# A change to a kernel

A Trainium2 kernel in raw Bass. Each change is traced through the code before it is run; then its result is given, and at the end why.

## The inputs

From the reference program:

~~~python
kernel_name = 'mk_flamingo_gated_d2_seqx_r8_9a874c'
~~~

The reference program's inputs, by name, type and shape:

~~~text
x: float32 [16, 64, 256]
ctx_512: float32 [16, 64, 64]
g_xattn: float32 [2]
g_ffn: float32 [2]
L0_ffn_wq_gate: int32 [704, 256]
L0_ffn_s_gate: float32 [704]
L0_ffn_wq_up: int32 [704, 256]
L0_ffn_s_up: float32 [704]
L0_ffn_wq_down: int32 [256, 704]
L0_ffn_s_down: float32 [256]
L1_xattn_Wc: float32 [256, 256]
L1_xattn_bc: float32 [256]
L1_ffn_gate_w: float32 [32, 256]
L1_ffn_w_gate_proj: float32 [32, 96, 256]
L1_ffn_w_up_proj: float32 [32, 96, 256]
L1_ffn_w_down_proj: float32 [32, 256, 96]
~~~

## The kernel

This version passes the check below. Parts that the changes do not touch are left out, as marked.

~~~python
from contextlib import ExitStack
import concourse.bass as bass
from concourse import mybir
ALU = mybir.AluOpType
ACT = mybir.ActivationFunctionType
AX = mybir.AxisListType
F32 = mybir.dt.float32
F32R = mybir.dt.float32r
I32 = mybir.dt.int32
P = 128
DM = 256
KC = DM // P
TT = 8
TOK = TT * P
HT = TT // 2
BATCH = 16
SEQ = 64
KEYS = 64
G = 4
BLK = 512
EXPERTS = 32
INNER = 96
TOPK = 8
EPQ = 4
CPQ = EPQ * INNER // P
QUADS = EXPERTS // EPQ
WPACK = 3 * DM
# ... lines 28 to 31 left out
MC = EXPERTS * INNER // P
NEG = -3.0e38
VW = 72
VPAD = 80
RING = 3
WHOLE = 3
SLOTS = 6
WRAW = 3
QP = 4
QT = TT // QP
QTOK = TOK // QP
PASS = tuple((q * F0, (q + 1) * F0) for q in range(QP)) + tuple((QP * F0 + h * MC, QP * F0 + (h + 1) * MC)
                                                              for h in range(2))
MOE0 = QP * F0
STEPS = MOE0 + 2 * MC
LOADS = F0 + 2 * MC
GB, UB, MASK = 0, 1, 7
# ... lines 49 to 55 stand in the diff
WARM = (12, 4, 6, 4)
BESIDE = {0: (((0, 15),), ((0, 16),)), 1: (((0, 17),), ()), 2: (((0, 18),), ((0, 19),)), 3: (((0, 20),), ()),
          4: (((0, 21),), ()), 5: (((0, 22),), ()),
          6: (((0, 23),), ((0, 24),)), 7: (((0, 25),), ()), 8: (((0, 26),), ((0, 27),)), 9: (((0, 28),), ()),
          10: (((0, 29),), ()), 11: (((0, 30),), ()),
          12: (((0, 31),), ((0, 32),)), 13: (((0, 33),), ((0, 34),)), 14: (((1, 0),), ((0, 35),)),
          15: (((1, 1),), ((1, 2), (0, 36))), 16: (((1, 3),), ((1, 4), (0, 37))),
          17: (((1, 5),), ((1, 6), (0, 38))), 18: (((1, 7),), ((1, 8),)), 19: (((1, 9),), ((1, 10),)),
          20: (((1, 11),), ()), 21: (((1, 12),), ()), 22: (((1, 13),), ((1, 14),))}
# ... lines 65 to 67 left out
BACK_AT = {7: 0, 13: 1, 19: 2, 25: 3}
# ... lines 69 to 76 left out
def moved(layer, t):
    at = [k for k in range(WHOLE, TT) if k % RING == t % RING]
    if layer == 0:
        return 16 * 16 * (at.index(t) + 1)
    slot = (TT + t) % RING
    below = [k for k in range(WHOLE, TT) if k % RING == slot]
    return 16 * 16 * len(below) + 16 * 8 * (at.index(t) + 1)
def pass_of(s):
    return next(p for p, (a, b) in enumerate(PASS) if a <= s < b)
def first(s):
    return s == PASS[pass_of(s)][0]
def last(s):
    return s + 1 == PASS[pass_of(s)][1]
def tokens(p):
    return slice(p * QTOK, (p + 1) * QTOK) if p < QP else slice((p - QP) * BLK, (p - QP + 1) * BLK)
def tiles(p):
    return range(p * QT, (p + 1) * QT) if p < QP else range((p - QP) * HT, (p - QP + 1) * HT)
def backs(p):
    return p * QT if p < QP else TT + (p - QP) * HT
def width(s):
    return QTOK if s < MOE0 else BLK
def quad(s):
    return (s - PASS[pass_of(s)][0]) // CPQ
class Chain:
    def __init__(self, eng, sem):
        self.eng, self.sem, self.n = eng, sem, 0
# ... lines 103 to 106 left out
    def wait(self, value=None):
# ... lines 108 to 111 left out
class Attention:
    def __init__(self, layer, kv_heads, vbd, sb, sem):
        self.layer, self.hk = layer, kv_heads
        self.d = DM // G // kv_heads
# ... lines 116 to 143 left out
        self.x_done = sem(n + "x_done")
# ... lines 145 to 158 left out
    def values_of(self, pair, b):
        at = (pair * BATCH + b) * VW
        return self.vbd[:, at:at + VW]
# ... lines 162 to 182 left out
    def x_bank(self, t):
        if self.layer == 0:
            return DB[0][0] if t < X_TWO else MB
# ... lines 186 to 190 left out
class Feed:
    def __init__(self, sem):
# ... lines 193 to 195 left out
        self.wh_ready = sem(n + "wh_ready")
        self.w_split = sem(n + "w_split")
        self.g_done = sem(n + "g_done")
        self.u_done = sem(n + "u_done")
        self.s_ready = sem(n + "s_ready")
        self.sg_done = sem(n + "sg_done")
        self.m_done = sem(n + "m_done")
        self.h_full = sem(n + "h_full")
# ... lines 204 to 212 stand in the diff
        self.gw_split = sem("r_gw_split")
        self.logits_done = sem("r_logits_done")
        self.d_ready = sem("r_d_ready")
        self.e_ready = sem("r_e_ready")
        self.w_ready = sem("r_w_ready")
        self.wt_done = sem("r_wt_done")
        self.wt_hi = sem("r_wt_hi")
        self.wt_lo = sem("r_wt_lo")
        self.wt_zero = sem("r_wt_zero")
        self.sel_loaded = sem("r_sel_loaded")
        self.sel_ready = sem("r_sel_ready")
        self.spread_done = sem("r_spread_done")
        self.chain = sem("r_chain")
def build(nc, x_in, ctx_t, ctx_in, g_xattn, g_ffn, w0, s_gate, s_up, s_down, wc_t, bc, gate_t, w1, ident_in,
          kmask0, kmask1, sel_in, out):
    with ExitStack() as stack:
        def sb(name, shape, dt=F32):
            return stack.enter_context(nc.sbuf_tensor(name, shape, dt))
        def sem(name):
            return stack.enter_context(nc.semaphore(name))
# ... lines 233 to 235 left out
        A = [Attention(0, 8, vbd0, sb, sem), Attention(1, 4, vbd1, sb, sem)]
        F = Feed(sem)
        R = Route(sem)
        x = sb("x", [P, TT, DM])
        ident = sb("ident", [P, P])
        ctx_k = sb("ctx_k", [P, BATCH, KEYS])
        khl = sb("khl", [P, BATCH, 2, KEYS], F32R)
        kh, kl = khl[:, :, 0], khl[:, :, 1]
        ctx_v = sb("ctx_v", [P, BATCH, 64])
        tg = sb("tg", [P, 4])
        sg = sb("sg", [P, F0])
# ... lines 247 to 254 stand in the diff
        gwh = sb("gwh", [P, KC, EXPERTS], F32R)
        gwl = sb("gwl", [P, KC, EXPERTS], F32R)
        neghalf = sb("neghalf", [P, TT])
        one = sb("one", [P, 1])
        stats = sb("stats", [P, TT, 6])
        mv = sb("mv", [P, TT, 2])
        ve = sb("ve", [P, TT])
        rstd = sb("rstd", [P, TT])
        nmr = sb("nmr", [P, TT])
        xn = sb("xn", [P, DM])
# ... lines 265 to 269 left out
        xm = sb("xm", [P, DM])
        xb = sb("xb", [P, 2, DM])
# ... lines 272 to 278 left out
        yt = sb("yt", [P, 2, DM])
        yts = sb("yts", [P, KC, P])
        xh = sb("xh", [P, KC, TOK], F32R)
        xl = sb("xl", [P, KC, TOK], F32R)
# ... lines 283 to 285 left out
        wh = sb("wh", [P, SLOTS, WPACK], F32R)
        wl = sb("wl", [P, SLOTS, WPACK], F32R)
# ... lines 288 to 290 left out
        hh = sb("hh", [P, 2, BLK], F32R)
        hl = sb("hl", [P, 2, BLK], F32R)
        ot = sb("ot", [P, KC, BLK])
# ... lines 294 to 298 left out
        sel_raw = ot[:].rearrange("p k n -> p (k n)")
        sel = sb("sel", [P, QUADS * P], F32R)
        wts = sb("wts", [P, 2, BLK], F32R)
        bank = [stack.enter_context(nc.psum_tensor(f"bank{i}", [P, 512], F32)) for i in range(8)]
# ... lines 303 to 308 left out
        w_const = sem("w_const")
        neg_ready = sem("neg_ready")
        tanh_ready = sem("tanh_ready")
        kh_ready = sem("kh_ready")
        kl_ready = sem("kl_ready")
        k_moved = [sem(f"k_moved{i}") for i in range(RING)]
        v_zeroed = [sem("v_zeroed0"), sem("v_zeroed1")]
        k0_ready = sem("k0_ready")
# ... lines 317 to 323 stand in the diff
            b = slice(2 * t, 2 * t + 2)
            shape = [P, 2, a.hk, KEYS]
            part = khl[:, :, r].bitcast(F32)
            slot = (a.layer * TT + t) % RING
            return ops.tensor_tensor(kbd[:, slot, :, r, 0:a.ns].rearrange("p b (h t) -> p b h t", t=KEYS),
                                     part[:, b, :].unsqueeze(2).to_broadcast(shape),
                                     a.kmask[:].unsqueeze(1).unsqueeze(3).to_broadcast(shape), ALU.mult
                                     ).then_inc(ready, 1)
        def value_ones(eng, ops, a):
            for e in range(2):
                ops.memset(a.diagonal(slice(64 * e, 64 * e + 64), 64 + e, 2, 1), 1.0).then_inc(a.ones_ready, 1)
                eng.wait_ge(a.ones_ready, e + 1)
        @block.sync
        def _(sp):
# ... lines 338 to 344 left out
            sp.dma_start(ident[:], ident_in).then_inc(i_loaded, 16)
            for dst, src in ((tg[:, 0:2], g_xattn), (tg[:, 2:4], g_ffn)):
                sp.dma_start(dst, src.rearrange("(a n) -> a n", a=1).to_broadcast([P, 2])).then_inc(g_loaded, 16)
# ... lines 348 to 353 left out
            def move_keys(a, t):
# ... lines 355 to 358 left out
                for h in range(a.hk):
                    for c in range(2):
                        row = slice(64 * c + h * a.d, 64 * c + (h + 1) * a.d)
                        sp.dma_start(kbd[row, slot, :, :, h * KEYS:(h + 1) * KEYS].rearrange("p b r t -> p (b r) t").bitcast(F32),
                                     khl[row, 2 * t:2 * t + 2].rearrange("p b r t -> p (b r) t").bitcast(F32)
                                     ).then_inc(k_moved[slot], 16)
            def load(i):
                if i >= WRAW:
                    sp.wait_ge(F.wf_ready if i - WRAW < F0 else F.w_split, i - WRAW + 1)
                dst, src = (wrawi, w0[i:i + 1]) if i < F0 else (wraw, w1[(i - F0) % MC:(i - F0) % MC + 1])
                sp.dma_start(dst[:, i % WRAW, :], src.rearrange("a p n -> (a p) n")).then_inc(F.w_loaded[i % WRAW], 16)
# ... lines 370 to 376 stand in the diff
                sp.dma_start(dst, src).then_inc(w_const, 16)
            sp.dma_start(sel_raw, sel_in).then_inc(R.sel_loaded, 16)
            def store(t0, t1):
                for t in range(t0, t1):
                    sp.wait_ge(F.x_done, TT + t + 1)
                    sp.dma_start(out_v[:, t, :], x[:, t, :]).then_inc(stored, 16)
            for i in range(2, LOADS):
                if i == LOADS - MC + 12:
# ... lines 385 to 396 left out
        def _(pool):
            ops = nc.gpsimd
            def power(a, t0, t1):
                pool.wait_ge(a.var_ready, t1)
                ops.tensor_scalar(ve[:, t0:t1].unsqueeze(2), mv[:, t0:t1, 1:2], EPS, None, ALU.add
                                  ).then_inc(a.eps_ready, t1 - t0)
                pool.wait_ge(a.eps_ready, t1)
                ops.tensor_tensor(rstd[:, t0:t1], ve[:, t0:t1], neghalf[:, 0:t1 - t0], ALU.pow
                                  ).then_inc(a.pow_ready, t1 - t0)
                pool.wait_ge(a.pow_ready, t1)
                for t in range(t0, t1):
                    ops.tensor_scalar(nmr[:, t:t + 1], mv[:, t, 0:1], rstd[:, t:t + 1], -1.0, ALU.mult, ALU.mult
                                      ).then_inc(a.rstd_ready, 1)
            def power2(a, t):
# ... lines 411 to 415 left out
                ops.tensor_scalar(ve2[:], mv2[:, 1:2], EPS, None, ALU.add).then_inc(a.eps2_ready, 1)
# ... lines 417 to 419 left out
                ops.tensor_scalar(nmr2[:], mv2[:, 0:1], rstd2[:], -1.0, ALU.mult, ALU.mult
                                  ).then_inc(a.rstd2_ready, 1)
            def q_split(a, t):
                src = xn[:].rearrange("p (g d) -> p g d", g=G)
# ... lines 424 to 428 left out
                ops.tensor_tensor(qs[:, :, 0, :], src, one[:].unsqueeze(2).to_broadcast([P, G, 64]), ALU.mult
                                  ).then_inc(a.qh_ready, 1)
                pool.wait_ge(a.qh_ready, t + 1)
                ops.tensor_tensor(qs[:, :, 1, :], src, qs[:, :, 0, :].bitcast(F32), ALU.subtract
# ... lines 433 to 444 left out
            def w_float(i):
# ... lines 446 to 448 left out
                ops.tensor_scalar(wf[:, i % 2, :], wrawi[:, i % WRAW, :], -ZERO_POINT, None, ALU.add
                                  ).then_inc(F.wf_ready, 1)
            def w_low(i):
                src = wf[:, i % 2, :] if i < F0 else wraw[:, i % WRAW, :]
                pool.wait_ge(F.wh_ready, i + 1)
                slot = (i if i < F0 else i - F0) % SLOTS
                ops.tensor_tensor(wl[:, slot, :], src, wh[:, slot, :].bitcast(F32), ALU.subtract
                                  ).then_inc(F.w_split, 1)
            def tick0(n):
# ... lines 458 to 468 left out
                if u == 2 and 0 <= t - 1 < TT:
                    pool.wait_ge(a.y_done, 2 * t)
                    ops.tensor_tensor(x[:, t - 1, :], x[:, t - 1, :], yt[:, (t - 1) % 2, :], ALU.add).then_inc(a.x_done, 1)
# ... lines 472 to 478 left out
                if n == 12:
                    pool.wait_ge(scales_ready, 1)
                    ops.tensor_tensor(suh[:], sgh[:], su[:], ALU.mult).then_inc(suh_ready, 1)
# ... lines 482 to 485 left out
            def tick1(h, i):
                a, (t, u), t0 = A[1], divmod(i, 2), h * HT
                for b in due("residual", h, i):
                    power2(a, b)
                if u == 0 and 0 <= t - 2 < HT:
                    b = t0 + t - 2
                    if b >= 2:
                        pool.wait_ge(a.x_done, b - 1)
                    ops.tensor_tensor(xb[:, b % 2, :], x[:, b, :], bcb[:], ALU.add).then_inc(a.xb_ready, 1)
                if u == 1 and t + 2 < HT:
                    q_split(a, t0 + t + 2)
                if u == 1 and t < HT and t0 + t + 2 < TT:
                    for r in range(2):
# ... lines 499 to 504 stand in the diff
            ops.memset(neghalf[:], -0.5).then_inc(neg_ready, 1)
            pool.wait_ge(v_zeroed[0], 2)
            value_ones(pool, ops, A[0])
            pool.wait_ge(neg_ready, 2)
            power(A[0], 0, 2)
            pool.wait_ge(kh_ready, 1)
            ops.tensor_tensor(kl[:, 0:4], ctx_k[:, 0:4], kh[:, 0:4].bitcast(F32), ALU.subtract).then_inc(kl_ready, 1)
            pool.wait_ge(k0_ready, 2)
            q_split(A[0], 1)
            pool.wait_ge(m_loaded, 16)
            for r in range(2):
                key_part(A[0], 1, r)
            pool.wait_ge(kh_ready, 2)
            ops.tensor_tensor(kl[:, 4:8], ctx_k[:, 4:8], kh[:, 4:8].bitcast(F32), ALU.subtract).then_inc(kl_ready, 1)
            pool.wait_ge(kl_ready, 2)
            for n in range(ALONE + 1):
                tick0(n)
            for s in range(STEPS):
                if s in START:
# ... lines 524 to 529 stand in the diff
                    w_low(F0 + m)
                for k, n in beside(s, 1):
                    tick(k, n + 1)
                if s == 4:
                    ops.memset(wts[:].bitcast(F32), 0.0).then_inc(R.wt_zero, 1)
                if s == 6:
                    ops.memset(vbd1[:], 0.0).then_inc(v_zeroed[1], 1)
                    pool.wait_ge(v_zeroed[1], 1)
                    value_ones(pool, ops, A[1])
# ... lines 539 to 548 left out
        def _(act):
            def copy(dst, src, scale=1.0):
                return nc.scalar.activation(dst, src, ACT.Copy, scale=scale)
            def value_half(a, e):
                half = slice(64 * e, 64 * e + 64)
                copy(a.diagonal(half, e * a.d, 2 * a.d, a.d),
                     ctx_v[half].rearrange("p b (j r) -> p j b r", r=2 * a.d)[:, :, :, e * a.d:(e + 1) * a.d],
                     tg[half, 0:1] if a.layer == 0 else 1.0).then_inc(a.v_ready, 1)
            def q_copy(a, t):
# ... lines 558 to 562 left out
                copy(qt[:, t % 2], bank[a.m_bank(t)][:].rearrange("p (g b s) -> p b g s", b=2, s=SEQ)
# ... lines 564 to 574 left out
                act.wait_ge(a.rstd2_ready, t + 1)
                if t:
                    act.wait_ge(a.xt_done, t)
                elif a.layer == 1:
                    act.wait_ge(A[0].xt_done, TT)
                nc.scalar.activation(xm[:], x[:, t, :], ACT.Identity, bias=nmr2[:], scale=rstd2[:]
                                     ).then_inc(a.xm_ready, 1)
            def scales():
# ... lines 583 to 589 stand in the diff
                if n >= 2:
                    act.wait_ge(a.pt_done, n - 1)
                elif a.layer == 1:
                    act.wait_ge(A[0].pt_done, A[0].total)
                nc.scalar.activation(pt[:, n % 2, :], dt_[:, n % 2, :], ACT.Exp, scale=a.scale).then_inc(a.p_ready, 1)
            def pt_copy(a, n):
                act.wait_ge(a.pt_done, n + 1)
                if n >= 2:
# ... lines 598 to 600 left out
                for j in (0, 2):
                    copy(pts[:, n % 2, j:j + 2, :], bank[a.p_bank(n)][:, j * P:(j + 2) * P].rearrange(
                        "p (j c) -> p j c", c=P)).then_inc(a.pts_ready, 1)
            def yt_copy(t):
# ... lines 605 to 608 left out
                copy(yts[:], bank[a.m_bank(t)][:, 0:DM].rearrange("p (k c) -> p k c", c=P)).then_inc(a.yts_ready, 1)
            def x_high(a, t):
                act.wait_ge(a.xt_done, t + 1)
                if a.layer == 1:
                    act.wait_ge(F.u_done, PASS[t // QT][1])
                copy(xh[:, :, t * P:(t + 1) * P], bank[a.x_bank(t)][:, 0:DM].rearrange("p (k c) -> p k c", c=P)
                     ).then_inc(a.xh_ready, 1)
            def w_high(i):
                if i < F0:
                    act.wait_ge(F.wf_ready, i + 1)
                    src, slot = wf[:, i % 2, :], i
                else:
                    act.wait_ge(F.w_loaded[i % WRAW], 16 * (i // WRAW + 1))
                    act.wait_ge(F.dn_done, i + 1)
                    src, slot = wraw[:, i % WRAW, :], (i - F0) % SLOTS
                copy(wh[:, slot, :], src).then_inc(F.wh_ready, 1)
            def tick0(n):
# ... lines 626 to 642 left out
                if n == 12:
                    act.wait_ge(R.sel_loaded, 16)
                    copy(sel[:], sel_raw).then_inc(R.sel_ready, 1)
# ... lines 646 to 649 left out
            def tick1(h, i):
                a, (t, u), t0, n = A[1], divmod(i, 2), h * HT, h * HT * 2 + i
                if u == 1 and t + 1 < HT:
                    q_copy(a, t0 + t + 1)
# ... lines 654 to 663 left out
                if u == 0 and t + 2 < HT:
                    layer_norm(a, t0 + t + 2)
            def tick(k, n):
                tick0(n) if k == 0 else tick1(k - 1, n)
            def gate(s):
                c, w = s % F0, width(s)
# ... lines 670 to 672 left out
                nc.scalar.activation(s_t[:, s % 2, 0:w], bank[GB][:, 0:w], ACT.Tanh,
                                     scale=sgh[:, c:c + 1] if s < MOE0 else 0.5).then_inc(F.s_ready, 1)
            def round_h(s):
                w = width(s)
                if s < MOE0:
                    act.wait_ge(F.m_done, s + 1)
                else:
                    act.wait_ge(F.h_full, s - MOE0 + 1)
# ... lines 681 to 698 stand in the diff
            def route_high(h):
                act.wait_ge(R.wt_done, h + 1)
                act.wait_ge(R.wt_zero, 1)
                copy(wts[0:EXPERTS, h, :], bank[PB][0:EXPERTS, :]).then_inc(R.wt_hi, 1)
            act.wait_ge(k_loaded[0], 32)
            copy(kh[:, 0:4], ctx_k[:, 0:4]).then_inc(kh_ready, 1)
            layer_norm(A[0], 0)
            nc.scalar.activation(qs[:, :, 0, :].rearrange("p g (h d) -> p h g d", d=A[0].d),
# ... lines 707 to 709 left out
            nc.scalar.activation(tg[:], tg[:], ACT.Tanh).then_inc(tanh_ready, 1)
# ... lines 711 to 713 left out
            copy(kh[:, 4:BATCH], ctx_k[:, 4:BATCH]).then_inc(kh_ready, 1)
# ... lines 715 to 724 left out
            for s in range(STEPS):
                gate(s)
                if s - 1 in ROUTED:
                    route_exp(ROUTED.index(s - 1))
                if s in START:
                    tick1(START[s], 0)
                for k, n in beside(s, 0):
                    tick(k, n + 1)
                m = s - MOE0 + PREP
# ... lines 734 to 741 stand in the diff
                    route_high(ROUTED.index(s - 1))
                if s + 2 in START:
                    layer_norm(A[1], START[s + 2] * HT)
# ... lines 745 to 751 stand in the diff
            chains = [Chain(dve, a.chain) for a in A]
            routing = Chain(dve, R.chain)
            def ln_stats(a, t0, t1):
                c = chains[a.layer]
                for t in range(t0, t1):
                    done = c.mark(ops.bn_stats(stats[:, t, :], x[:, t, :]))
                c.wait(done)
                for t in range(t0, t1):
                    ops.bn_aggr(mv[:, t, :], stats[:, t, :]).then_inc(a.var_ready, 1)
            def maximum(a, n):
                dve.wait_ge(a.scored, n + 1)
                s = bank[a.s_bank(n)][:].rearrange("p (h t) -> p h t", t=KEYS)
                return chains[a.layer].mark(ops.reduce_max(mx[:, n % 2, :], s, AX.X))
            def shift(a, n, done):
# ... lines 766 to 770 left out
                ops.tensor_tensor(dt_[:, n % 2, :].rearrange("p (h t) -> p h t", t=KEYS),
                                  bank[a.s_bank(n)][:].rearrange("p (h t) -> p h t", t=KEYS),
                                  mx[:, n % 2, :].unsqueeze(2).to_broadcast([P, 8, KEYS]), ALU.subtract
                                  ).then_inc(a.sub_done, 1)
            def normalise(a, t, b2):
                c, q = chains[a.layer], 2 * t + b2
                dve.wait_ge(a.av_done, a.units // 2 * (q + 1))
                o = bank[a.v_bank(q)][:, 0:2 * P].rearrange("p (i c) -> p i c", c=P)
                rs = rc[:, b2, 0:2 * a.hk].rearrange("p (i h) -> p i h", i=2)
                c.link(ops.reciprocal(rs, o[:, :, 64:64 + a.hk]))
                if b2 == 0 and t >= 2:
                    dve.wait_ge(a.x_done if a.layer == 0 else a.yt_done, t - 1)
                elif b2 == 0 and a.layer == 1:
                    dve.wait_ge(A[0].x_done, TT - 1 + t)
                for g2 in range(2):
                    pi, po = slice(64 * g2, 64 * g2 + 64), slice(64 * b2, 64 * b2 + 64)
                    done = ops.tensor_tensor(
                        yt[po, t % 2].rearrange("p (h i g d) -> p i h g d", h=a.hk, i=2, g=2)[:, :, :, g2, :],
                        o[pi, :, 0:64].rearrange("p i (h d) -> p i h d", d=a.d),
                        rs[pi].unsqueeze(3).to_broadcast([64, 2, a.hk, a.d]), ALU.mult)
                done.then_inc(a.y_done, 1)
            def residual(t):
# ... lines 793 to 795 left out
                ops.scalar_tensor_tensor(x[:, t, :], bank[a.m_bank(t)][:, 0:DM], tg[:, 1:2], xb[:, t % 2, :],
                                         ALU.mult, ALU.add).then_inc(a.x_done, 1)
            def next_stats(a, t):
                c = chains[a.layer]
                dve.wait_ge(a.x_done, t + 1)
# ... lines 801 to 806 left out
            def x_low(a, t):
                dve.wait_ge(a.xh_ready, t + 1)
                tok = slice(t * P, (t + 1) * P)
                ops.tensor_tensor(xl[:, :, tok], bank[a.x_bank(t)][:, 0:DM].rearrange("p (k c) -> p k c", c=P),
                                  xh[:, :, tok].bitcast(F32), ALU.subtract).then_inc(a.xl_ready, 1)
            def tick0(n):
# ... lines 813 to 830 left out
                if n == 26:
                    ops.tensor_copy(gwh[:], gw[:]).then_inc(R.gw_split, 1)
                    dve.wait_ge(R.gw_split, 1)
                    ops.tensor_tensor(gwl[:], gw[:], gwh[:].bitcast(F32), ALU.subtract).then_inc(R.gw_split, 1)
            def tick1(h, i):
                a, (t, u), t0, n = A[1], divmod(i, 2), h * HT, h * HT * 2 + i
# ... lines 837 to 850 left out
            def gate(s):
                k, w = s % 2, width(s)
                dve.wait_ge(F.s_ready, s + 1)
                ops.scalar_tensor_tensor(t_t[:, k, 0:w], s_t[:, k, 0:w], 1.0, bank[GB][:, 0:w], ALU.add, ALU.mult
                                         ).then_inc(F.sg_done, 1)
            def multiply(s):
                k, w = s % 2, width(s)
                dve.wait_ge(F.u_done, s + 1)
                dve.wait_ge(F.sg_done, s + 1)
                if s < MOE0:
                    c = s % F0
                    dve.wait_ge(suh_ready, 1)
                    ops.scalar_tensor_tensor(h_t[:, k, 0:w], bank[UB][:, 0:w], suh[:, c:c + 1], t_t[:, k, 0:w],
                                             ALU.mult, ALU.mult).then_inc(F.m_done, 1)
                else:
                    ops.tensor_tensor(t_t[:, k, :], bank[UB][:], t_t[:, k, :], ALU.mult).then_inc(F.m_done, 1)
            def weigh(s):
                k = s % 2
                dve.wait_ge(F.m_done, s + 1)
                dve.wait_ge(R.spread_done, (pass_of(s) - QP) * QUADS + quad(s) + 1)
                ops.tensor_tensor(h_t[:, k, :], bank[MASK][:], t_t[:, k, :], ALU.mult).then_inc(F.h_full, 1)
            def split_h(s):
                k, w = s % 2, width(s)
# ... lines 874 to 892 stand in the diff
                    dve.wait_ge(R.wt_done, h)
                routing.link(ops.tensor_copy(lg[:], bank[A[1].m_bank(h * HT)][:, 3 * P:4 * P].rearrange(
                    "p (t e) -> p t e", e=EXPERTS)))
                for t in range(HT):
                    done = routing.mark(ops.max(top[:, t, :], lg[:, t, :]))
                routing.wait(done)
                ops.tensor_tensor(ew[:], lg[:], top[:, :, 0:1].to_broadcast([P, HT, EXPERTS]), ALU.subtract
                                  ).then_inc(R.d_ready, 1)
# ... lines 901 to 904 left out
            def route_norm(h):
                dve.wait_ge(R.e_ready, h + 1)
                routing.link(ops.tensor_tensor(ew[:], ew[:], rep[:], ALU.mult))
                routing.link(ops.reduce_sum(esum[:], ew[:], AX.X))
                routing.link(ops.reciprocal(esum[:], esum[:]))
                ops.scalar_tensor_tensor(ew[:], ew[:], 0.5, esum[:].unsqueeze(2).to_broadcast([P, HT, EXPERTS]),
                                         ALU.mult, ALU.mult).then_inc(R.w_ready, 1)
            def route_low(h):
                dve.wait_ge(R.wt_hi, h + 1)
                ops.tensor_tensor(wts[EXPERTS:2 * EXPERTS, h, :], bank[PB][0:EXPERTS, :],
                                  wts[0:EXPERTS, h, :].bitcast(F32), ALU.subtract).then_inc(R.wt_lo, 1)
# ... lines 916 to 922 left out
            dve.wait_ge(A[0].xn_ready, 1)
            dve.wait_ge(A[0].qh_ready, 1)
            ops.tensor_tensor(qs[:, :, 1, :], xn[:].rearrange("p (g d) -> p g d", g=G),
                              qs[:, :, 0, :].bitcast(F32), ALU.subtract).then_inc(A[0].q_split, 1)
            dve.wait_ge(kl_ready, 1)
            keys(ops, A[0], 0, 1, k0_ready)
            for n in range(ALONE + 1):
                tick0(n)
# ... lines 931 to 944 stand in the diff
                    weigh(s)
                if s - 1 in ROUTED:
# ... lines 947 to 965 stand in the diff
                pe.wait_ge(a.q_split, t + 1)
                if t:
                    pe.wait_ge(a.q_ready, t)
                if a.layer == 0 and t - 3 >= X_TWO:
                    pe.wait_ge(a.xl_ready, t - 2)
                if a.layer == 1 and t == 0:
                    pe.wait_ge(A[0].sub_done, A[0].total)
                if a.layer == 1 and t > HT:
                    pe.wait_ge(a.pts_ready, 2 * (2 * t - 2))
                for g in range(G):
                    done = nc.tensor.transpose(bank[a.m_bank(t)][:, g * P:(g + 1) * P],
                                               qs[:, g, :, :].rearrange("p r d -> p (r d)").bitcast(F32), ident[:])
                done.then_inc(a.q_transposed, 1)
            def scores(a, n):
# ... lines 980 to 994 left out
                for i, gp in enumerate(gps):
                    for r in range(2):
                        done = nc.tensor.matmul(bank[a.s_bank(n)][:, i * a.ns:(i + 1) * a.ns],
# ... lines 998 to 1000 left out
            def p_transposes(a, n):
# ... lines 1002 to 1006 left out
                if a.layer == 1 and n >= 2 * HT:
# ... lines 1008 to 1010 left out
                    if u == 0 and t - 3 >= HT:
                        pe.wait_ge(a.x_done, t - 2)
                    if u == 1 and t - 2 >= HT:
                        pe.wait_ge(a.yts_ready, t - 1)
                for j in range(4):
                    done = nc.tensor.transpose(bank[a.p_bank(n)][:, j * P:(j + 1) * P],
                                               pt[:, n % 2, j * P:(j + 1) * P], ident[:])
                done.then_inc(a.pt_done, 1)
            def values(a, n):
# ... lines 1020 to 1029 left out
                for j in range(4):
# ... lines 1031 to 1033 left out
                    done = nc.tensor.matmul(bank[a.v_bank(q)][:, gp * P:gp * P + VW], pts[:, n % 2, j, :],
                                            a.values_of(pair, q), start=(pair == 0), stop=(pair == a.npair - 1))
                done.then_inc(a.av_done, 1)
            def y_transposes(t):
                a = A[1]
                pe.wait_ge(a.y_done, 2 * (t + 1))
                if t % HT:
                    pe.wait_ge(a.x_done, t)
# ... lines 1042 to 1044 left out
                for k in range(KC):
                    done = nc.tensor.transpose(bank[a.m_bank(t)][:, k * P:(k + 1) * P], yt[:, t % 2, k * P:(k + 1) * P],
                                               ident[:])
                done.then_inc(a.yt_done, 1)
            def project(t):
# ... lines 1050 to 1053 left out
                for k in range(KC):
                    done = nc.tensor.matmul(bank[a.m_bank(t)][:, 0:DM], yts[:, k, :], wc[:, k, :], start=(k == 0),
                                            stop=(k == KC - 1))
                done.then_inc(a.proj_done, 1)
            def x_transposes(a, t):
# ... lines 1059 to 1067 left out
                for k in range(KC):
                    done = nc.tensor.transpose(bank[a.x_bank(t)][:, k * P:(k + 1) * P], xm[:, k * P:(k + 1) * P],
                                               ident[:])
                done.then_inc(a.xt_done, 1)
            def logits(t):
# ... lines 1073 to 1076 left out
                pe.wait_ge(a.x_done, min(t + 2, end))
                if t >= HT:
                    pe.wait_ge(a.pts_ready, 2 * a.total)
                if t == 0:
                    pe.wait_ge(R.gw_split, 2)
                col = 3 * P + t % HT * EXPERTS
                tok = slice(t * P, (t + 1) * P)
                for k in range(KC):
                    for i, (xs, ws) in enumerate(((xh, gwh), (xh, gwl), (xl, gwh))):
                        done = nc.tensor.matmul(bank[a.m_bank(t)][:, col:col + EXPERTS], xs[:, k, tok], ws[:, k, :],
                                                start=(k == 0 and i == 0), stop=(k == KC - 1 and i == 2))
                if t % HT == HT - 1:
                    done.then_inc(R.logits_done, 1)
# ... lines 1090 to 1101 left out
            def tick1(h, i):
                a, (t, u), t0, n = A[1], divmod(i, 2), h * HT, h * HT * 2 + i
                if u == 0 and t + 1 < HT:
                    q_transposes(a, t0 + t + 1)
# ... lines 1106 to 1125 left out
            def product(o, w_sl, slot, rh, rl, first, stop, reopened=False):
                nc.tensor.matmul(o, wh[:, slot, w_sl], rh, start=first, stop=False, skip_group_check=reopened)
                nc.tensor.matmul(o, wh[:, slot, w_sl], rl, start=False, stop=False, skip_group_check=reopened)
                return nc.tensor.matmul(o, wl[:, slot, w_sl], rh, start=False, stop=stop, skip_group_check=reopened)
            def slot_of(s):
                return (s % F0 if s < MOE0 else s - MOE0) % SLOTS
            def gate(s):
                p = pass_of(s)
                if s < F0:
                    pe.wait_ge(F.w_split, s + 1)
                elif s >= MOE0:
                    pe.wait_ge(F.w_split, s - MOE0 + F0 + 1)
                if first(s):
                    pe.wait_ge(A[p // QP].xl_ready, (p + 1) * QT if p < QP else (p - QP + 1) * HT)
# ... lines 1140 to 1144 left out
                for h in range(KC):
                    done = product(bank[GB][:, 0:width(s)], slice(h * P, (h + 1) * P), slot_of(s), xh[:, h, tok],
                                   xl[:, h, tok], h == 0, h == KC - 1)
                done.then_inc(F.g_done, 1)
            def up(s):
                if s == 0:
                    pe.wait_ge(A[0].y_done, TWO // 2)
                else:
                    pe.wait_ge(F.m_done, s)
                tok = tokens(pass_of(s))
                for h in range(KC):
# ... lines 1156 to 1195 stand in the diff
                    done = nc.tensor.transpose(bank[PB][0:EXPERTS, t * P:(t + 1) * P], ew[:, t, :], ident[:])
                done.then_inc(R.wt_done, 1)
            def spread(s):
                h = pass_of(s) - QP
                if quad(s) == 0:
                    pe.wait_ge(R.sel_ready, 1)
                    pe.wait_ge(R.wt_lo, h + 1)
                if s > MOE0:
                    pe.wait_ge(F.h_full, s - MOE0)
                nc.tensor.matmul(bank[MASK][:], sel[:, quad(s) * P:(quad(s) + 1) * P], wts[:, h, :], start=True,
                                 stop=True).then_inc(R.spread_done, 1)
            def turn_over(n):
                for _ in range(n):
                    nc.tensor.transpose(bank[DB[0][0]][:, 0:P], ident[:], ident[:])
            pe.wait_ge(i_loaded, 16)
            turn_over(WARM[0])
            q_transposes(A[0], 0)
            turn_over(WARM[1])
            scores(A[0], 0)
            for n in range(ALONE):
                tick0(n)
                if n + 2 < len(WARM):
                    turn_over(WARM[n + 2])
            for s in range(STEPS):
# ... lines 1220 to 1229 stand in the diff
                if s:
                    down(s - 1)
                for k, n in beside(s, 1):
                    tick(k, n)
                if s + 1 in START:
                    q_transposes(A[1], START[s + 1] * HT)
# ... lines 1236 to 1243 stand in the diff
    import numpy as np
    import concourse.bacc as bacc
    from concourse import mybir as mb
    from concourse.bass_utils import run_bass_kernel_spmd as run
    A = np.asarray
    def halves(rows, n):
        return rows.reshape(n, P, KC, P).transpose(0, 3, 2, 1).reshape(n, P, DM)
    def own_rows(heads):
# ... lines 1252 to 1255 left out
    down0 = np.pad(A(L0_ffn_wq_down).T, ((0, pad), (0, 0)))
    w0 = np.concatenate([halves(gate0, F0), halves(up0, F0), down0.reshape(F0, P, DM)], 2)
    s_gate = np.pad(A(L0_ffn_s_gate), (0, pad)).reshape(F0, P).T
    s_up = np.pad(A(L0_ffn_s_up), (0, pad)).reshape(F0, P).T
    def rows(w):
        return w.reshape(EXPERTS // EPQ, EPQ, CPQ, 32, DM).transpose(0, 2, 1, 3, 4).reshape(MC * P, DM)
    w1 = np.concatenate([halves(rows(A(L1_ffn_w_gate_proj)), MC), halves(rows(A(L1_ffn_w_up_proj)), MC),
                         rows(A(L1_ffn_w_down_proj).transpose(0, 2, 1)).reshape(MC, P, DM)], 2)
    ctx = A(ctx_512)
    ins = {
        "x_in": A(x).reshape(TOK, DM),
        "ctx_t": ctx.transpose(2, 0, 1).reshape(64, BATCH * KEYS),
        "ctx_in": ctx,
        "g_xattn": A(g_xattn),
        "g_ffn": A(g_ffn),
# ... lines 1271 to 1277 stand in the diff
        "w1": w1,
        "ident_in": np.eye(P, dtype=np.float32),
        "kmask0": own_rows(8),
        "kmask1": own_rows(4),
        "sel_in": np.pad(np.tile(np.repeat(np.eye(EXPERTS, dtype=np.float32), 32, axis=1), (2, 1)),
                         ((0, P - 2 * EXPERTS), (0, 0))),
    }
    nc = bacc.Bacc("TRN2", target_bir_lowering=False, num_devices=1)
# ... lines 1286 to 1290 left out
    args.append(nc.dram_tensor("out", (TOK, DM), F32, kind="ExternalOutput").ap())
    build(nc, *args)
    r = run(nc, [arrays], core_ids=[0])
    return r.results[0]["out"].reshape(BATCH, SEQ, DM)
~~~

## The check

Each version is built for the chip and then run in the instruction-level simulator with its race detector on. The run must end, and the outputs must be finite and agree with the reference within bounds. A version can fail by a data race, a semaphore race, a deadlock, NaN or inf, wrong values, a read of memory that it has not written, or a refusal by the build. The simulator fills memory that was never written with NaN and refuses most reads of bytes that still belong to an earlier tile.

## Change 1, to the kernel above

~~~diff
--- before.py
+++ after.py
@@ -49,7 +49,6 @@
 DB = ((2, 2),) * QP + ((2, 3), (4, 5))
 SB, PB, VB, MB = 4, 5, 6, 7
 SB2 = 3
-BACK = ((2, 3, 2, 3), (2, 3, 6, 0))
 TWO = 12
 X_TWO = 2
 ALONE = 15
@@ -204,9 +203,8 @@
         self.hh_ready = sem(n + "hh_ready")
         self.h_split = sem(n + "h_split")
         self.dn_done = sem(n + "dn_done")
-        self.ot_act = sem(n + "ot_act")
-        self.ot_dve = sem(n + "ot_dve")
-        self.back_done = sem(n + "back_done")
+        self.pair_done = sem(n + "pair_done")
+        self.taken = sem(n + "taken")
         self.x_done = sem(n + "x_done")
 class Route:
     def __init__(self, sem):
@@ -247,8 +245,7 @@
         su = sb("su", [P, F0])
         sgh = sb("sgh", [P, F0])
         suh = sb("suh", [P, F0])
-        sd = sb("sd", [P, KC])
-        sdt = sb("sdt", [P, KC])
+        sdb = sb("sdb", [P, DM])
         wc = sb("wc", [P, KC, DM])
         bcb = sb("bcb", [P, DM])
         gw = sb("gw", [P, KC, EXPERTS])
@@ -317,7 +314,7 @@
         bcb_ready = sem("bcb_ready")
         scales_ready = sem("scales_ready")
         suh_ready = sem("suh_ready")
-        sdt_ready = sem("sdt_ready")
+        sdb_ready = sem("sdb_ready")
         stored = sem("stored")
         block = stack.enter_context(nc.Block())
         def keys(ops, a, t, r, ready):
@@ -370,7 +367,7 @@
             load(0)
             sp.dma_start(x[:, 4:TT, :], x_v[:, 4:TT, :]).then_inc(x_loaded[2], 16)
             load(1)
-            for dst, src in ((sg[:], s_gate), (su[:], s_up), (sd[:], s_down),
+            for dst, src in ((sg[:], s_gate), (su[:], s_up), (sdb[:], s_down.rearrange("(a n) -> a n", a=1).to_broadcast([P, DM])),
                              (wc[:], wc_t.rearrange("(k p) n -> p k n", p=P)),
                              (bcb[:], bc.rearrange("(a n) -> a n", a=1).to_broadcast([P, DM])),
                              (gw[:], gate_t.rearrange("(k p) n -> p k n", p=P)), (A[1].kmask[:], kmask1)):
@@ -499,6 +496,11 @@
                         key_part(a, t0 + t + 2, r)
             def tick(k, n):
                 tick0(n) if k == 0 else tick1(k - 1, n)
+            def add_quarter(p):
+                t0, t1 = p * QT, (p + 1) * QT
+                pool.wait_ge(F.taken, p + 1)
+                ops.tensor_tensor(x[:, t0:t1, :], x[:, t0:t1, :], ot[:, 0, :].rearrange("p (t d) -> p t d", d=DM), ALU.add
+                                  ).then_inc(F.x_done, QT)
             half = 4 * BATCH * VW // 2
             ops.memset(vbd0[:, half:], 0.0).then_inc(v_zeroed[0], 1)
             ops.memset(one[:], 1.0).then_inc(neg_ready, 1)
@@ -524,6 +526,8 @@
                     tick1(START[s], 0)
                 for k, n in beside(s, 0):
                     tick(k, n + 1)
+                if s in BACK_AT:
+                    add_quarter(BACK_AT[s])
                 m = s - MOE0 + PREP - 1
                 if 0 <= m < 2 * MC:
                     pool.wait_ge(F.h_split, s)
@@ -583,7 +587,7 @@
                 act.wait_ge(w_const, 16 * 7)
                 act.wait_ge(tanh_ready, 1)
                 copy(sgh[:], sg[:], 0.5).then_inc(scales_ready, 1)
-                copy(sdt[:], sd[:], tg[:, 2:3]).then_inc(sdt_ready, 1)
+                copy(sdb[:], sdb[:], tg[:, 2:3]).then_inc(sdb_ready, 1)
                 copy(bcb[:], bcb[:], tg[:, 1:2]).then_inc(bcb_ready, 1)
             def exp(a, n):
                 act.wait_ge(a.sub_done, n + 1)
@@ -681,18 +685,6 @@
                 if s >= 2:
                     act.wait_ge(F.dn_done, s - 1)
                 copy(hh[:, s % 2, 0:w], h_t[:, s % 2, 0:w]).then_inc(F.hh_ready, 1)
-            def take_out(p):
-                act.wait_ge(F.dn_done, PASS[p][1])
-                if p:
-                    act.wait_ge(F.back_done, backs(p))
-                if p < QP:
-                    act.wait_ge(R.sel_ready, 1)
-                    act.wait_ge(sdt_ready, 1)
-                    for h in range(KC):
-                        copy(ot[:, h, 0:QTOK], bank[DB[p][h]][:, h * QTOK:(h + 1) * QTOK], sdt[:, h:h + 1]
-                             ).then_inc(F.ot_act, 1)
-                else:
-                    copy(ot[:, 0, :], bank[DB[p][0]][:], tg[:, 3:4]).then_inc(F.ot_act, 1)
             def route_exp(h):
                 act.wait_ge(R.d_ready, h + 1)
                 nc.scalar.activation(ew[:], ew[:], ACT.Exp).then_inc(R.e_ready, 1)
@@ -734,8 +726,6 @@
                 if 0 <= m < 2 * MC:
                     w_high(F0 + m)
                 round_h(s)
-                if s and first(s):
-                    take_out(pass_of(s) - 1)
                 for k, n in beside(s, 1):
                     tick(k, n + 1)
                 if s - 1 in ROUTED:
@@ -745,7 +735,6 @@
                 if s + 1 in START:
                     layer_norm(A[1], START[s + 1] * HT + 1)
                     q_copy(A[1], START[s + 1] * HT)
-            take_out(2 + QP - 1)
         @block.vector
         def _(dve):
             ops = nc.vector
@@ -874,19 +863,23 @@
                 dve.wait_ge(F.hh_ready, s + 1)
                 ops.tensor_tensor(hl[:, k, 0:w], h_t[:, k, 0:w], hh[:, k, 0:w].bitcast(F32), ALU.subtract
                                   ).then_inc(F.h_split, 1)
-            def take_out(p):
+            def take_quarter(p):
                 dve.wait_ge(F.dn_done, PASS[p][1])
-                dve.wait_ge(F.back_done, backs(p))
-                ops.tensor_scalar(ot[:, 1, :], bank[DB[p][1]][:], tg[:, 3:4], None, ALU.mult).then_inc(F.ot_dve, 1)
-            def add_quarter(p):
-                t0, t1 = p * QT, (p + 1) * QT
-                dve.wait_ge(F.back_done, t1)
-                ops.tensor_tensor(x[:, t0:t1, :], bank[DB[p][0]][:].rearrange("p (t d) -> p t d", d=DM),
-                                  x[:, t0:t1, :], ALU.add).then_inc(F.x_done, QT)
-            def add_tile(p, t):
-                tile = tiles(p)[t]
-                dve.wait_ge(F.back_done, backs(p) + t + 1)
-                ops.tensor_tensor(x[:, tile, :], bank[BACK[p - QP][t]][:, 0:DM], x[:, tile, :], ALU.add).then_inc(F.x_done, 1)
+                dve.wait_ge(sdb_ready, 1)
+                dve.wait_ge(R.sel_ready, 1)
+                if p:
+                    dve.wait_ge(F.x_done, backs(p))
+                ops.tensor_tensor(ot[:, 0, :].rearrange("p (t d) -> p t d", d=DM),
+                                  bank[DB[p][0]][:].rearrange("p (t d) -> p t d", d=DM),
+                                  sdb[:].unsqueeze(1).to_broadcast([P, QT, DM]), ALU.mult).then_inc(F.taken, 1)
+            def add_pair(p, i):
+                t0 = tiles(p)[2 * i]
+                if p == QP:
+                    dve.wait_ge(F.dn_done, PASS[p][1])
+                else:
+                    dve.wait_ge(F.pair_done, i + 1)
+                ops.scalar_tensor_tensor(x[:, t0:t0 + 2, :], bank[DB[p][i]][:].rearrange("p (t d) -> p t d", d=DM),
+                                         tg[:, 3:4], x[:, t0:t0 + 2, :], ALU.mult, ALU.add).then_inc(F.x_done, 2)
             def route(h):
                 dve.wait_ge(R.logits_done, h + 1)
                 if h:
@@ -931,14 +924,14 @@
             for s in range(STEPS):
                 if s:
                     split_h(s - 1)
+                if s in BACK_AT:
+                    take_quarter(BACK_AT[s])
                 if s - 2 in ROUTED:
                     route_low(ROUTED.index(s - 2))
                 if s in START:
                     tick1(START[s], 0)
                 for k, n in beside(s, 0):
                     tick(k, n + 1)
-                if s in BACK_AT:
-                    add_quarter(BACK_AT[s])
                 gate(s)
                 multiply(s)
                 if s >= MOE0:
@@ -947,19 +940,16 @@
                     route_norm(ROUTED.index(s - 1))
                 for k, n in beside(s, 1):
                     tick(k, n + 1)
-                if s == PASS[QP + 1][0]:
-                    take_out(QP)
-                if 0 <= s - PASS[QP + 1][0] - 1 < HT:
-                    add_tile(QP, s - PASS[QP + 1][0] - 1)
+                if 0 <= s - PASS[QP + 1][0] - 1 < HT // 2:
+                    add_pair(QP, s - PASS[QP + 1][0] - 1)
                 if s in BACK_AT:
                     dve.wait_ge(F.x_done, backs(BACK_AT[s] + 1))
                     ln_stats(A[1], backs(BACK_AT[s]), backs(BACK_AT[s] + 1))
                 if s in ROUTED:
                     route(ROUTED.index(s))
             split_h(STEPS - 1)
-            take_out(QP + 1)
-            for t in range(HT):
-                add_tile(QP + 1, t)
+            for i in range(HT // 2):
+                add_pair(QP + 1, i)
         @block.tensor
         def _(pe):
             def q_transposes(a, t):
@@ -1156,40 +1146,34 @@
                     done = product(bank[UB][:, 0:width(s)], slice(DM + h * P, DM + (h + 1) * P), slot_of(s),
                                    xh[:, h, tok], xl[:, h, tok], h == 0, h == KC - 1)
                 done.then_inc(F.u_done, 1)
+            def down_part(s, t, hs, ws, i):
+                p = pass_of(s)
+                return nc.tensor.matmul(bank[DB[p][t // 2]][:, t % 2 * DM:(t % 2 + 1) * DM],
+                                        hs[:, s % 2, t * P:(t + 1) * P], ws[:, slot_of(s), 2 * DM:3 * DM],
+                                        start=first(s) and i == 0 and t % 2 == 0, stop=last(s) and i == 2,
+                                        skip_group_check=True)
             def down(s):
-                p, k, w = pass_of(s), s % 2, width(s)
-                pe.wait_ge(F.h_split, s + 1)
+                p = pass_of(s)
+                pe.wait_ge(F.hh_ready, s + 1)
                 if first(s) and 0 < p <= QP:
-                    pe.wait_ge(F.x_done, backs(p))
+                    pe.wait_ge(F.taken, p)
                 if first(s) and p == QP:
                     pe.wait_ge(R.d_ready, 1)
                 if first(s) and p == QP + 1:
                     pe.wait_ge(A[1].xl_ready, TT)
                     pe.wait_ge(R.wt_lo, 2)
-                for h in range(KC):
-                    at = h * QTOK if p < QP else 0
-                    done = product(bank[DB[p][h]][:, at:at + w], slice(2 * DM + h * P, 2 * DM + (h + 1) * P),
-                                   slot_of(s), hh[:, k, 0:w], hl[:, k, 0:w], first(s) and (h == 0 or p >= QP), last(s),
-                                   reopened=True)
-                    if h == 0 and s + 1 >= MOE0 and s + 1 < STEPS and quad(s + 1) * CPQ == s + 1 - PASS[pass_of(s + 1)][0]:
-                        spread(s + 1)
-                done.then_inc(F.dn_done, 1)
-            def back_quarter(p):
-                pe.wait_ge(F.ot_act, KC * (p + 1))
-                for t in range(QT):
-                    for h in range(KC):
-                        done = nc.tensor.transpose(bank[DB[p][0]][:, t * DM + h * P:t * DM + (h + 1) * P],
-                                                   ot[:, h, t * P:(t + 1) * P], ident[:])
-                done.then_inc(F.back_done, QT)
-            def back_tile(p, t):
-                pe.wait_ge(F.ot_act, KC * QP + p - QP + 1)
-                pe.wait_ge(F.ot_dve, p - QP + 1)
-                if t >= 2 or p > QP:
-                    pe.wait_ge(F.x_done, backs(p) + t - 1 if p == QP else backs(p))
-                for h in range(KC):
-                    done = nc.tensor.transpose(bank[BACK[p - QP][t]][:, h * P:(h + 1) * P], ot[:, h, t * P:(t + 1) * P],
-                                               ident[:])
-                done.then_inc(F.back_done, 1)
+                for t in range(len(tiles(p))):
+                    down_part(s, t, hh, wh, 0)
+                    down_part(s, t, hh, wl, 1)
+                if s + 1 >= MOE0 and s + 1 < STEPS and quad(s + 1) * CPQ == s + 1 - PASS[pass_of(s + 1)][0]:
+                    spread(s + 1)
+                pe.wait_ge(F.h_split, s + 1)
+                for t in range(len(tiles(p))):
+                    done = down_part(s, t, hl, wh, 2)
+                    if s == STEPS - 1 and t % 2:
+                        done.then_inc(F.pair_done, 1)
+                if s < STEPS - 1:
+                    done.then_inc(F.dn_done, 1)
             def route_transposes(h):
                 pe.wait_ge(R.w_ready, h + 1)
                 for t in range(HT):
@@ -1220,10 +1204,6 @@
                 gate(s)
                 if s in START:
                     scores(A[1], START[s] * 2 * HT)
-                if s in BACK_AT:
-                    back_quarter(BACK_AT[s])
-                if 0 <= s - PASS[QP + 1][0] - 1 < HT:
-                    back_tile(QP, s - PASS[QP + 1][0] - 1)
                 for k, n in beside(s, 0):
                     tick(k, n)
                 up(s)
@@ -1236,8 +1216,6 @@
                 if s - 1 in ROUTED:
                     route_transposes(ROUTED.index(s - 1))
             down(STEPS - 1)
-            for t in range(HT):
-                back_tile(QP + 1, t)
 def kernel(x, ctx_512, g_xattn, g_ffn, L0_ffn_wq_gate, L0_ffn_s_gate, L0_ffn_wq_up, L0_ffn_s_up, L0_ffn_wq_down,
            L0_ffn_s_down, L1_xattn_Wc, L1_xattn_bc, L1_ffn_gate_w, L1_ffn_w_gate_proj, L1_ffn_w_up_proj,
            L1_ffn_w_down_proj):
@@ -1271,7 +1249,7 @@
         "w0": w0,
         "s_gate": s_gate,
         "s_up": s_up,
-        "s_down": A(L0_ffn_s_down).reshape(KC, P).T,
+        "s_down": A(L0_ffn_s_down),
         "wc_t": A(L1_xattn_Wc).T,
         "bc": A(L1_xattn_bc),
         "gate_t": A(L1_ffn_gate_w).T,
~~~

### Trace

**Step 1. The hunks, in order.**
- `BACK` goes (bank table of the old back transposes).
- Feed: `ot_act`, `ot_dve`, `back_done` go; `pair_done`, `taken` come.
- `sd`, `sdt` go; `sdb` [P, 256] comes (1024 bytes a partition).
- `sdt_ready` becomes `sdb_ready`.
- The `w_const` list loads `sdb` by broadcast.
- Pool gains `add_quarter`: x += ot[:, 0], `F.x_done` += 2.
- Pool calls it at `s in BACK_AT`.
- ACT `scales` scales `sdb` in place.
- ACT `take_out` and its two calls go.
- DVE: `take_quarter` (bank 2 to ot, `taken`) and `add_pair` (banks to x) replace `take_out`, `add_quarter`, `add_tile`; the call places move.
- PE: `down` becomes `down_part` with tokens on the output partitions; the back transposes go.
- Host: `s_down` becomes the plain vector.

**Step 2. Constants.** `BACK_AT` = {7, 13, 19, 25} and `SLOTS` = 6 fit F0 = 6, though its line is left out. Then MOE0 = 24, MC = 24, STEPS = 72, and the passes end at 6, 12, 18, 24, 48, 72.

**Step 3. Is the new product the right one?** Stationary is `hs[:, s % 2, t*P:(t+1)*P]` (inner by 128 tokens), moving is `ws[:, slot, 512:768]` (inner by 256). The output is 128 tokens by 256 features: half a bank, x's layout. The host keeps down as [F0, P, DM] with inner rows, so contraction is over inner. The three parts are hh·wh, hh·wl, hl·wh, the same terms as before. All operands are F32R as before, and 128 stationary and 256 moving columns are within limits.

**Step 4. Do the start flags lose a partial sum?** For s = 0, t = 0, i = 0 has start=True on bank 2 columns 0:256 and clears the whole bank's bits on all four quadrants. t = 0, i = 1 adds. t = 1, i = 0 has start=False; its columns 256:512 have clear bits, so it overwrites. By the Trainium skill's PSUM page, one `first_mm` on the first matmul issued, with disjoint columns, is a sound idiom. For s = 24, t = 2 starts bank 3. At s = 25 no start occurs and everything adds. No other matmul on bank 2 between is printed. The sums hold.

**Step 5. Waiting on `hh_ready` first: is hl or wl read early?** hl is read only after `pe.wait_ge(F.h_split, s + 1)`. wl is covered by gate's `w_split`, waited earlier on PE. Reuse of slot s % 2: `round_h(s)` waits `dn_done` s-1, meaning down(s-2) has finished, and `split_h(s)` waits `hh_ready`, so hl is covered too. `dn_done` sits on the last matmul, and matmuls complete in order.

**Step 6. Did the early `h_split` wait protect banks?** It used to precede both the first matmul and `spread(s + 1)`.
- down(0), bank 2: gate(0) waits `xl_ready` 2, the readers of layer 0's x_bank for t < 2. `hh_ready` 1 also follows multiply(0) on DVE.
- down(24), banks 2 and 3: `taken` 4 and `d_ready` 1; `d_ready` follows the half's earlier DVE reads.
- down(48), banks 4 and 5: `xl_ready` 8 and `wt_lo` 2.
- spread(24), bank 7: `wt_lo` 1, on DVE behind route(0) and the half's `x_low`. spread(27) waits `h_full` 3, so weigh(26) has read the mask.

Each lost order has its own wait.

**Step 7. Quarter hand-off, p = 0.** At DVE step 7, after split_h(6), `take_quarter(0)` waits `dn_done` 6. PE issues down(5) in its step 6, needing only h_split(5) from DVE step 6. PE's down(6), in step 7, waits `taken` 1 before restarting bank 2; its hh_ready 7 comes from ACT step 6. DVE needs nothing from down(6) before the take, so no cycle arises and reader and writer of bank 2 are apart. p = 3: DVE step 25 waits `dn_done` 24 (down(23), PE step 24); down(24), PE step 25, waits `taken` 4.

**Step 8. ot.** ot carries the raw sel load. `dve.wait_ge(R.sel_ready, 1)` puts the first write after ACT's read. Overwrite at p = 1: `F.x_done` ≥ 2 comes from Pool's add that read ot. The shape is 2 by 256 on 512 columns. Pool touches only SBUF.

**Step 9. Does Pool's add race on x?** Tiles 0, 1 were last written by Pool in tick0 and read by stats and by ACT into xm. `taken` 1 follows down(5), gate(0), `xl_ready`, `xt_done`, `xm_ready`, which itself followed those statistics. Afterwards DVE waits `F.x_done` 2 before `ln_stats(A[1], ...)`. ACT's later read needs `rstd_ready`, made by Pool's `power` after `var_ready`. Pool's later `xb` read lies behind that same `var_ready`.

**Step 10. Deadlock at the `F.x_done` wait.** DVE step 7 waits 2 after its ticks. Pool step 7 runs tick0(26), then add_quarter(0); DVE ran its tick0(26) before. At step 13 Pool runs tick0(34), then the add; DVE has run tick0(34) and tick0(35). At 25 the first BESIDE set is empty, so nothing there precedes Pool's add; w_low follows it. No loop closes.

**Step 11. sdb.** Seven DMAs feed `w_const` and ACT waits 16 * 7. The copy reads `tg[:, 2:3]` after `tanh_ready`. DVE waits `sdb_ready`. The factor is sd·tanh(g), varying along features, which is now the free dimension: correct. `scales` is called in a left-out line; `scales_ready` already relies on it.

**Step 12. Layer 1 adds.** DVE s = 49: `add_pair(4, 0)` takes bank 2 into x[:, 0:2]; s = 50: bank 3 into x[:, 2:4]. `dn_done` 48 comes from down(47) in PE step 48. PE then accumulates in 4 and 5. The operands are one PSUM tensor, one SBUF tensor and a [P, 1] scalar, all legal. The residual write of x on DVE was long since waited through `A[1].x_done`.

**Step 13. Tail.** At s = 71 `dn_done` is not raised; the maximum is 71. Printed waits reach 70 (round_h(71)), 54 (w_high) and 48. `pair_done` rises on the hl parts of t = 1 and t = 3. DVE reads bank 4 while PE writes bank 5: different banks. add_pair(5, 1) waits 2.

**Step 14. `F.x_done` counts.** Pool brings 2, 4, 6, 8; DVE adds only after having waited 8, giving 10, 12, 14, 16. The store waits TT + t + 1 = 9 to 16, each met only once its own pair is complete. The two incrementing engines are ordered.

**Step 15. Leftovers.** No printed line still uses a removed name. SBUF grows by about 1 KiB; the total cannot be formed from the printed lines. `"s_down"` as a vector matches the `(a n)` view, like `bc`.

**Step 16. Weighing.** No fault was found. The riskiest new access is PE restarting bank 2 against DVE's read of the quarter, closed by `pe.wait_ge(F.taken, p)`; next is Pool's write of x, closed by DVE's `F.x_done` wait before `ln_stats`. Remaining doubt lies in left-out lines and in space. The forecast is that the version should pass.

Verdict before the run: it passes the check (chance of passing: 86 in 100).

### Result

The version passed the check.

## Why change 1 passed

A near version failed with a data race:

~~~text
PsumBankConflict: PSUM bank conflict (core 0): DVE READ(bank4) and the earlier PE WRITE(bank4) both use PSUM bank 4, partitions 0-31, and nothing orders them: the earlier instruction is PE instruction #2320 and engine DVE is only synchronized with PE instructions through #2319.
Prior Instruction I-6520 :  PE Matmult out=[dt.float32@bank4_set+256:[[512, 128], [1, 256]]] in=[dt.float32r@wh_set+4352:[[4608, 128], [1, 256]], dt.float32r@hl_set+640:[[1024, 128], [1, 128]]] start_tensor_calc=False stop_tensor_calc=True tile_size=(128, 128) tile_position=(0, 0)  update:S[f_tile_done]++1
[cut]
~~~

From that version to this one (the hunks that bear on the fault; 2 others are left out):

~~~diff
--- before.py
+++ after.py
@@ -873,12 +873,12 @@
                                   bank[DB[p][0]][:].rearrange("p (t d) -> p t d", d=DM),
                                   sdb[:].unsqueeze(1).to_broadcast([P, QT, DM]), ALU.mult).then_inc(F.taken, 1)
-            def add_tile(p, t):
-                tile = tiles(p)[t]
+            def add_pair(p, i):
+                t0 = tiles(p)[2 * i]
                 if p == QP:
                     dve.wait_ge(F.dn_done, PASS[p][1])
                 else:
-                    dve.wait_ge(F.tile_done, t + 1)
-                ops.scalar_tensor_tensor(x[:, tile, :], bank[DB[p][t // 2]][:, t % 2 * DM:(t % 2 + 1) * DM], tg[:, 3:4],
-                                         x[:, tile, :], ALU.mult, ALU.add).then_inc(F.x_done, 1)
+                    dve.wait_ge(F.pair_done, i + 1)
+                ops.scalar_tensor_tensor(x[:, t0:t0 + 2, :], bank[DB[p][i]][:].rearrange("p (t d) -> p t d", d=DM),
+                                         tg[:, 3:4], x[:, t0:t0 + 2, :], ALU.mult, ALU.add).then_inc(F.x_done, 2)
             def route(h):
                 dve.wait_ge(R.logits_done, h + 1)
@@ -949,6 +949,6 @@
                     route(ROUTED.index(s))
             split_h(STEPS - 1)
-            for t in range(HT):
-                add_tile(QP + 1, t)
+            for i in range(HT // 2):
+                add_pair(QP + 1, i)
         @block.tensor
         def _(pe):
@@ -1171,6 +1171,6 @@
                 for t in range(len(tiles(p))):
                     done = down_part(s, t, hl, wh, 2)
-                    if s == STEPS - 1:
-                        done.then_inc(F.tile_done, 1)
+                    if s == STEPS - 1 and t % 2:
+                        done.then_inc(F.pair_done, 1)
                 if s < STEPS - 1:
                     done.then_inc(F.dn_done, 1)
~~~

The weakest place is the tail. DVE reads bank 4 for the last two pairs' first add while PE is still finishing `down(STEPS - 1)`. What keeps it right is `if s == STEPS - 1 and t % 2:` before `done.then_inc(F.pair_done, 1)`. The first increment sits on the t = 1 low-part matmul, the last write to bank 4. DVE's `add_pair(5, 0)` waits for 1, and PE then writes only bank 5. `add_pair(5, 1)` waits for 2, raised by t = 3.

The near version raised `tile_done` on every t. The message shows this: DVE was synchronised through PE #2319, likely t = 0. PE #2320, which nothing orders before DVE's read, writes `bank4_set+256` from `hl_set+640`, which is slot 1, tokens 128 to 255, so t = 1. DVE read columns 0:256 and PE wrote 256:512.

The deciding rule is that two engines conflict on a bank and 32-partition quadrant, not on bytes. It comes from the message and from the PSUM skill page, which says disjoint columns still raise `PSUM_COLLISION`. On a chip the near version would likely do harm (not run). `add_pair(4, i)` waits for `dn_done` 48, and by then PE is writing banks 4 and 5, not 2 and 3.

The trace in hindsight. The forecast was right. Step 13 decided it: it placed `pair_done` on t = 1 and t = 3 and set DVE on bank 4 against PE on bank 5. Step 16 ranked the `taken` hand-off above this tail, though the near version broke at the tail. Step 10's "At 25 the first BESIDE set is empty" rests on left-out lines 65 to 67, where more entries could be added, and it did not run step 19. Step 2's F0 = 6 and step 11's call of `scales` also rest on unseen lines. The pass settles space; it settles deadlock and these orders in the simulator only.

To carry over. When a PSUM read is released tile by tile from a matmul group still running, check that the increment sits on the last write to that bank in the quadrants read, or on a later matmul, not merely on the last write to the columns read.
